# A change to a kernel

A Trainium2 kernel in raw Bass. Each change is traced through the code before it is run; then its result is given, and at the end why.

## The inputs

From the reference program:

~~~python
kernel_name = 'mk_recurrent_d1_jaxref_r4_88aa77'
~~~

The reference program's inputs, by name, type and shape:

~~~text
L0_attn_x_bld: float32 [4, 1024, 256]
L0_attn_Wq: float32 [256, 16, 64]
L0_attn_Wkv_down: float32 [256, 64]
L0_attn_Wk_up: float32 [64, 16, 64]
L0_attn_Wv_up: float32 [64, 16, 64]
L0_attn_Wout: float32 [16, 64, 256]
L0_ffn_wqkv: float32 [2, 256, 1536]
L0_ffn_q_scale: float32 [2, 64]
L0_ffn_k_scale: float32 [2, 64]
L0_ffn_wo: float32 [2, 512, 256]
L0_ffn_ln_g: float32 [2, 256]
L0_ffn_ln_b: float32 [2, 256]
L0_ffn_w1: float32 [2, 256, 1364]
L0_ffn_b1: float32 [2, 1364]
L0_ffn_w2: float32 [2, 682, 256]
L0_ffn_b2: float32 [2, 256]
~~~

## The kernel

This version passes the check below. Parts that the changes do not touch are left out, as marked.

~~~python
from contextlib import ExitStack
import itertools
import numpy as np
import concourse.bass as bass
from concourse import mybir
F32 = mybir.dt.float32
F32R = mybir.dt.float32r
ALU = mybir.AluOpType
ACT = mybir.ActivationFunctionType
AX_X = mybir.AxisListType.X
AX_XY = mybir.AxisListType.XY
P = 128
B, N, D = 4, 1024, 256
KD = D // P
NT = N // P
# ... lines 16 to 20 left out
TZ = 2
# ... lines 22 to 24 left out
DH = 64
LH = 8
LP = LH // 2
INNER = LH * DH
DEPTH = 2
# ... lines 30 to 33 left out
GH = 16
GP = GH // 2
# ... lines 36 to 39 left out
SQ = 32
def rows_of(j):
    return HW if j < HT - 1 else HREM
def rotary_tables():
# ... lines 44 to 50 left out
    scale = np.power(base[None, :], power[:, None]).astype(f)
# ... lines 52 to 54 left out
def semaphores(nc, ctx, prefix, names):
    return {n: ctx.enter_context(nc.semaphore(prefix + n)) for n in names.split()}
def clear(nc, sems):
    with nc.Block() as block:
        @block.gpsimd
        def _(pool):
            for sem in sems.values():
                pool.sem_clear(sem)
def forget(pool, sems):
    for sem in sems.values():
# ... lines 65 to 84 left out
def stage_front(nc, x, A, G, xnorm, turns, kept, ident, eps, small, wqkv, ps):
    (wqkv_d, q_scale, k_scale, wo, ln_g, ln_b, w1, b1, w2, b2, rot) = A
# ... lines 87 to 91 left out
    with ExitStack() as ctx:
        sb = lambda n, sh, dt=F32: ctx.enter_context(nc.sbuf_tensor(n, sh, dt))
        s = semaphores(nc, ctx, "f_", "x_in0 x_in1 x_in2 x_in3 stats moments dev rstd xn xnT copied load rot_in w_in0 w_in1 w_in2 w_in3 "
                       "whi wlo zero masked scaled tab tq tk turned g g_out o o_out g_in turns0 turns1 xn_out0 "
                       "xn_out1 xn_out2 xn_out3 gq go")
        late = "tab copied load g_out o_out whi wlo turns0 turns1 gq go xn_out0 xn_out1 xn_out2 xn_out3".split()
        over, last = ({n: sem for n, sem in s.items() if (n in late) == some} for some in (False, True))
# ... lines 99 to 117 left out
        NB = KD * NC
        with nc.Block() as block:
            @block.sync
            def _(sp):
                def tokens(b):
                    sp.dma_start(xtok[:, b, :, :], x[b].rearrange("(t p) d -> p t d", p=P)).then_inc(s[f"x_in{b}"], 16)
# ... lines 124 to 171 left out
            def _(dve):
                def moments(b):
                    dve.wait_ge(s[f"x_in{b}"], 16)
                    for t in range(NT):
                        dve.bn_stats(bst[:, b, t, :], xtok[:, b, t, :]).then_inc(s["stats"], 1)
                    for t in range(NT):
                        dve.wait_ge(s["stats"], NT * b + t + 1)
                        dve.bn_aggr(mv[:, b, t, :], bst[:, b, t, :]).then_inc(s["moments"], 1)
                def norms(b):
# ... lines 181 to 183 left out
                    for t in range(NT):
                        dve.tensor_scalar(xtok[:, b, t, :], xtok[:, b, t, :], mv[:, b, t, 0:1], rstd[:, b, t:t + 1],
                                          ALU.subtract, ALU.mult).then_inc(s["xn"], 1)
# ... lines 187 to 196 left out
                dve.tensor_scalar(qsc[:, :, 0, :], qsc[:, :, 0, :], 8.0, None, ALU.mult).then_inc(s["scaled"], 1)
# ... lines 198 to 208 left out
            def _(pool):
                pool.memset(mask[:, :], 0.0).then_inc(s["zero"], 1)
                pool.wait_ge(s["scaled"], 1)
# ... lines 212 to 229 left out
            def _(pe):
                def tokens(b):
                    for kt in range(KD):
                        for c in range(NC):
                            if b:
                                pe.wait_ge(s["copied"], NB * (b - 1) + kt * NC + c + 1)
                            for t in range(TC):
                                g = c * TC + t
                                pe.wait_ge(s["xn"], NT * b + g + 1)
# ... lines 239 to 281 left out
            def _(act):
                def deviations(b):
                    act.wait_ge(s["moments"], NT * (b + 1))
# ... lines 285 to 299 left out
                def queries():
                    for k in range(KD):
                        for a in range(2):
                            i = 2 * k + a
                            act.wait_ge(s["g"], i + 1)
                            act.activation(gq_s[:, k, :].rearrange("p (j a n) -> p j a n", j=GP, a=2)[:, :, a, :],
                                           ps[:, 4 + i, :].rearrange("p (j n) -> p j n", j=GP), ACT.Copy,
                                           scale=DH ** -0.5).then_inc(s["g_out"], 1)
# ... lines 308 to 325 left out
class Flow:
    PIECES, FIRST = 12, 4
    TILES = ("load", "split", "proj", "norm", "val", "turn", "scores", "share", "scale", "blocks", "move", "weigh", "divide")
# ... lines 329 to 359 left out
        at = self.DUE[engine][kind]
# ... lines 361 to 365 left out
    def events(self, engine):
        found = []
        for kind, at in self.DUE[engine].items():
            if kind == "bring":
                some = [(kind, n) for n in range(self.FIRST, DEPTH * self.PIECES)]
            else:
                some = [(kind, n) for n in range(self.T if kind in self.TILES else self.Q)]
                if isinstance(at, tuple):
                    some = [e + (i,) for e in some for i in range(len(at))]
# ... lines 375 to 378 left out
        self.bank, self.before = {}, {}
# ... lines 380 to 394 left out
def layers(nc, hold, ahead, A, small, wqkv_parts, turns, xnorm, mid, state, ident, ones, eps, ps):
    (wqkv, q_scale, k_scale, wo, ln_g, ln_b, w1, b1, w2, b2, rot) = A
    b1c, b2c, lg, lb, mask = (small[n] for n in ("b1", "b2", "lg", "lb", "mask"))
    flow = Flow()
    T, Q, PIECES, FIRST = flow.T, flow.Q, flow.PIECES, flow.FIRST
    H2, NV, NA, NP, HALF = DH // 2, 5, 3, 2, 3 * INNER // 2
    NB, MOVED = P // SQ, 16 * (P // SQ) ** 2
    with ExitStack() as ctx:
# ... lines 403 to 421 left out
        mx = sb("l_mx", [P, 2, 2, 4])
        sm = sb("l_sm", [P, 2, 2, 4])
        rl = sb("l_rl", [P, 2, 2, 4])
        PP = sb("l_pp", [P, NP, 4, 2 * P])
        BT = sb("l_bt", [P, NB, 2, 4, 2, SQ])
        PT = sb("l_pt", [P, 2, NB, 2, 4, 2, SQ])
# ... lines 428 to 452 left out
        heads = lambda ap: ap.rearrange("p k (h d) -> p k h d", h=LH)
# ... lines 454 to 486 left out
        with nc.Block() as block:
            @block.sync
            def _(sp):
                def load(g):
# ... lines 491 to 495 left out
                    if l:
                        sp.wait_ge(s["out"], 16 * ((g - B * NT) // TC + 1))
                    first = 1 if t == 0 else 0
                    sp.dma_start(xt[:, g % 2, 0, :], src[:, 0, t * P:(t + 1) * P]).then_inc(s[f"x_in{g % 2}"], 16)
                    sp.dma_start(xt[:, g % 2, 1, first:P], src[:, 1, t * P - 1 + first:(t + 1) * P - 1]
                                 ).then_inc(s[f"x_in{g % 2}"], 16)
# ... lines 502 to 521 left out
                def move(g):
                    sp.wait_ge(s["blocks"], 2 * (g + 1))
                    if g >= 2:
                        sp.wait_ge(s["pv"], g - 1)
                    for i in range(NB):
                        for j in range(NB):
                            sp.dma_start(PT[j * SQ:(j + 1) * SQ, g % 2, i, :, :, :, :],
                                         BT[i * SQ:(i + 1) * SQ, j, :, :, :, :]).then_inc(s[f"pt{g % 2}"], 16)
                def store(q):
# ... lines 531 to 554 left out
            def _(pe):
# ... lines 556 to 578 left out
                def scores(g, h, bank):
# ... lines 580 to 592 left out
                    last.then_inc(s["sc"], 1)
                def weigh(g, bank):
# ... lines 595 to 606 left out
                    last.then_inc(s["pv"], 1)
                def project(q, bank):
                    pe.wait_ge(s["clo"], TC * (q + 1))
                    if q % (B * NC) == 0:
                        pe.wait_ge(s["wlo"], cut(PIECES * (q // (B * NC)) + 5))
                    for m in range(KD):
                        f = slice(m * P, (m + 1) * P)
                        three(pe, ps[:, bank + m, :], [(Wo_hi[:, k, f], Wo_lo[:, k, f], ch[:, k, :], cl[:, k, :])
                                                       for k in range(LP)]).then_inc(s["wo"], 1)
# ... lines 616 to 681 left out
            def _(act):
                act.preload_act_table_set("natural_log_exp_and_others")
                def split(g):
                    act.wait_ge(s[f"x_in{g % 2}"], 32 * (g // 2 + 1))
                    act.wait_ge(s["xz"], g // NT + 1)
                    if g >= 2:
                        act.wait_ge(s["vp"], g - 1)
                        act.wait_ge(s["qk"], g - 1)
                    act.activation(xh[:, g % 2, :, :], xt[:, g % 2, :, :], ACT.Copy).then_inc(s["xhi"], 1)
# ... lines 691 to 695 left out
                def norms(g):
# ... lines 697 to 701 left out
                    act.activation(rn0[:, g % 2, :], lnq[:, g % 2, :], ACT.Exp, scale=-0.5).then_inc(s["rn0"], 1)
                def val(g, bank):
                    act.wait_ge(s["vp"], g + 1)
                    if g >= NV:
                        act.wait_ge(s["pv"], g - NV + 2)
                    act.activation(vv[:, g % NV, :], ps[:, bank, :], ACT.Copy).then_inc(s["v"], 1)
                def turn(g, bank):
                    act.wait_ge(s["turn"], g + 1)
                    if g >= 2:
                        act.wait_ge(s["sc"], 2 * (g - 1))
                    act.activation(Kh[:, both(g), :, :].rearrange("p i j n -> p i (j n)"), ps[:, bank:bank + 2, :],
                                   ACT.Copy).then_inc(s["qkhi"], 1)
                def exps(g, h, bank):
                    i, n = 2 * g + h, width(g)
                    if i >= NP:
                        act.wait_ge(s["blocks"], i - NP + 1)
                    if g >= 2:
                        act.wait_ge(s["rl"], i - 3)
                    for a in range(2):
                        for jj in range(2):
                            at = 2 * a + jj
                            act.wait_ge(s["mx"], 4 * i + 2 * a + 2)
                            act.activation(PP[:, i % NP, at, 0:n], ps[:, bank + a, jj * 2 * P:jj * 2 * P + n], ACT.Exp,
                                           bias=mx[:, g % 2, h, at:at + 1], scale=-1.0, accum_out=sm[:, g % 2, h, at:at + 1]
                                           ).then_inc(s["ex"], 1)
                def divide(g, bank):
                    act.wait_ge(s["pv"], g + 1)
                    if g // TC:
                        act.wait_ge(s["wo"], KD * (g // TC))
                    act.activation(ch[:, :, g % TC * P:(g % TC + 1) * P], ps[:, bank, :].rearrange("p (j q) -> p j q", j=LP),
                                   ACT.Copy).then_inc(s["chi"], 1)
# ... lines 733 to 737 left out
                def deviate(q, bank):
# ... lines 739 to 745 left out
                    act.activation(vr[:, :], vl[:, :], ACT.Exp, scale=-0.5).then_inc(s["vr"], 1)
# ... lines 747 to 762 left out
                def gate(q, j):
# ... lines 764 to 794 left out
            def _(dve):
                def bring(n):
                    l, p = n // PIECES, n % PIECES
                    dve.wait_ge(s[f"w_in{n % 2}"], landed(n))
                    if l:
                        sem, value = (("vp", B * NT) if p < 4 else ("wo", KD * B * NC) if p < 6 else
                                      ("upa", HT * B * NC) if p < 10 else ("dn", HT * B * NC))
                        dve.wait_ge(s[sem], value)
                        if p < 4:
                            dve.wait_ge(s["qk"], B * NT)
# ... lines 805 to 833 left out
                def largest(g, h, bank):
# ... lines 835 to 839 left out
                    dve.wait_ge(s["sc"], i + 1)
                    if g >= 2:
                        dve.wait_ge(s["ex"], 4 * (i - 3))
                    for a in range(2):
                        for jj in range(2):
                            at = 2 * a + jj
                            block_ = ps[:, bank + a, jj * 2 * P:jj * 2 * P + n]
                            dve.tensor_tensor_reduce(block_, block_, mk, -1.0, BIG, ALU.add, ALU.min,
                                                     mx[:, g % 2, h, at:at + 1]).then_inc(s["mx"], 1)
                def share(g, h):
                    i = 2 * g + h
                    dve.wait_ge(s["ex"], 4 * (i + 1))
                    if g >= 2:
                        dve.wait_ge(s["scaled"], i - 3)
                    dve.reciprocal(rl[:, g % 2, h, :], sm[:, g % 2, h, :]).then_inc(s["rl"], 1)
                def blocks(g, h):
                    i, n = 2 * g + h, width(g)
                    dve.wait_ge(s["scaled"], i + 1)
# ... lines 858 to 861 left out
                    dve.transpose(BT[:, :, h, :, 0:n // P, :].rearrange("p j a r q -> p a r j q"),
                                  PP[:, i % NP, :, 0:n].rearrange("p a (r j q) -> p a r j q", j=NB, q=SQ)
                                  ).then_inc(s["blocks"], 1)
                def divide(g, bank):
                    dve.wait_ge(s["chi"], g + 1)
                    cols = slice(g % TC * P, (g % TC + 1) * P)
                    dve.tensor_tensor(cl[:, :, cols], ps[:, bank, :].rearrange("p (j q) -> p j q", j=LP), ch[:, :, cols],
                                      ALU.subtract).then_inc(s["clo"], 1)
                def residual(q, bank):
                    dve.wait_ge(s["xw_in"], 16 * (q + 1))
                    for k in range(KD):
                        dve.wait_ge(s["wo"], KD * q + k + 1)
# ... lines 874 to 940 left out
            def _(pool):
                def split(g):
                    pool.wait_ge(s["xhi"], g + 1)
                    pool.tensor_tensor(xl[:, g % 2, :, :], xt[:, g % 2, :, :], xh[:, g % 2, :, :], ALU.subtract
                                       ).then_inc(s["xlo"], 1)
                    if g + 2 < T and leads(g + 2):
                        pool.wait_ge(s["xlo"], g + 1)
                        pool.memset(xt[:, g % 2, 1, 0:1], 0.0).then_inc(s["xz"], 1)
# ... lines 949 to 965 left out
                def scale(g, h):
                    i, n = 2 * g + h, width(g)
                    pool.wait_ge(s["rl"], i + 1)
                    view = PP[:, i % NP, :, 0:n]
                    pool.tensor_tensor(view, view, rl[:, g % 2, h, :].unsqueeze(2).to_broadcast([P, 4, n]), ALU.mult
                                       ).then_inc(s["scaled"], 1)
# ... lines 972 to 980 left out
                def gate(q, j):
# ... lines 982 to 986 left out
                pool.memset(BT[:, :, :, :, :, :], 0.0).then_inc(s["blank"], 1)
                for e in flow.program["pool"]:
                    if e[0] == "split":
                        split(e[1])
                    elif e[0] == "norm":
                        norms(e[1])
                    elif e[0] == "scale":
                        scale(e[1], e[2])
                    elif e[0] == "var":
                        deviate(e[1])
                    elif e[0] == "gate":
                        gate(e[1], e[2])
    return s
def stage_g(nc, s, over, first_in, room, x, kept, xnorm, state, out, ident, ps):
    with ExitStack() as ctx:
        sb = lambda n, sh, dt=F32: ctx.enter_context(nc.sbuf_tensor(n, sh, dt))
        two = lambda n, sh: (sb(n + "_hi", sh, F32R), sb(n + "_lo", sh, F32R))
        room(ctx)
        weights = two("g_wq", [P, KD, GH * DH]) + two("g_wo", [P, GP, D]) + two("g_wk", [P, KD, 2 * DH])
        consts = (sb("g_eye", [P, 2, P], F32R), sb("g_cut", [P, 2, P], F32R))
        attend_g(nc, s, over, first_in, x, xnorm, state, out, ident, ps, weights, consts)
# ... lines 1008 to 1013 stand in the diff
              "back": 30.91},
        "act": {"split_x": -31.25, "latent": -45.22, "values": -28.31, "query": -23.3, "exp": -3.37,
# ... lines 1016 to 1022 stand in the diff
               "weigh": ("act", "evacuate"), "wout": ("dve", "gate"), "back": ("dve", "back")}
    def __init__(self):
        self.units = [(b, t, r) for b in range(B) for c in range(NZ) for r in range(4 if c * TZ >= self.LONG else 2)
                      for t in range(c * TZ, (c + 1) * TZ)]
        self.pairs, self.first, self.start, now = [], [], [], 0.0
        self.chunk, self.used, self.heads = [None] * (Z + 1), {}, [0]
        for u, (b, t, r) in enumerate(self.units):
            z = (b * NT + t) // TZ
            if self.chunk[z] is None:
                self.chunk[z] = len(self.pairs)
            self.first.append(len(self.pairs))
            for p in range(self.count(u)):
# ... lines 1035 to 1037 left out
                self.heads.append(self.heads[-1] + self.wide(t))
                now += self.COST[t]
        self.first.append(len(self.pairs))
# ... lines 1041 to 1043 left out
        for k, (u, p) in enumerate(self.pairs):
            if self.units[u][1] in (4, 5):
                self.thirds[k] = len(self.thirds) + 1
        self.unit_of = [self.pairs[k][0] for k in self.chunk[:Z]] + [len(self.units)]
        K, U = len(self.pairs), len(self.units)
        heads = [(k, a) for k in range(K) for a in range(self.heads[k + 1] - self.heads[k])]
        apart = [(k, a) for k, a in heads if a == 0 or self.apart(k)]
        some = [(k, a) for k, a in heads if a == 0 or self.long(k)]
        events = {"scores": [e for k in range(K) for e in self.steps(k)], "share": [("share", k) for k in range(K)],
                  "exp": [("exp", k, a) for k, a in heads], "scale": [("scale", k) for k in range(K)],
                  "largest": [("largest", k, a) for k, a in apart], "blocks": [("blocks", k, a) for k, a in some],
                  "weigh": [("weigh", u, i) for u in range(U) for i in range(2 if self.units[u][1] else 1)],
                  "query": [("query", z, i) for z in range(Z) for i in range(GP // 2)],
                  "wout": [("wout", z, m) for z in range(Z) for m in range(KD)],
# ... lines 1058 to 1083 left out
    def rank(self, engine, event):
        kind, n = event[:2]
        at = self.RANK[engine][kind]
        if kind in ("scores", "share", "exp", "scale", "largest", "blocks"):
            return self.start[n] + at
        if kind in ("weigh", "evacuate", "divide", "move"):
            return self.start[self.first[n + 1] - 1] + at
        if kind in ("split_x", "latent", "values"):
            return self.start[self.chunk[n]] + at
        if kind == "query":
            return self.start[self.chunk[n]] + event[2] * (self.start[self.chunk[n + 1]] - self.start[self.chunk[n]]) / 4 + at
        if kind in ("xn", "f") or (kind == "gate" and engine == "act"):
            return self.start[self.chunk[2 * n]] + at
        return self.start[self.chunk[n + 1]] + at
    def cost(self, engine, event):
        kind, n = event[:2]
        if kind in ("scores", "share", "exp", "scale", "largest", "blocks"):
            t = self.units[self.pairs[n][0]][1]
            w, heads = (t + 1) * P, self.wide(t)
            if kind == "scores":
                parts = [256] * 3 if t in (4, 5) else [min(w - c, CH) for c in range(0, w, CH)]
                if len(event) > 2:
                    return 0.15 + 3 * (w / 2 / 2400 + 0.018) + 0.09 * event[2]
                return 0.1 + heads / 2 * (0.18 + sum(3 * (c / 2400 + (0.018 if c > P else 0.056)) for c in parts))
            return {"share": 0.12, "exp": 0.235 + 0.00084 * w, "scale": 0.06 + 0.00183 * w * heads}.get(
                kind, 0.08 + 0.00104 * w * (1 if (self.apart(n) if kind == "largest" else self.long(n)) else heads))
        if kind == "weigh":
            t = self.units[n][1]
            some = 1 if t == 0 else (t + 2) // 2 if event[2] == 0 else t + 1 - (t + 2) // 2
            return 0.1 + some * (0.44 if t >= self.LONG else 0.91)
# ... lines 1114 to 1121 stand in the diff
                ("pool", "split_x"): 1.25}.get((engine, kind), 0.6)
    LANDING = {"xn": 4.5, "f": 4.5, "x": 3.5, "store": 3.0, "move": 2.5}
    def needs(self, engine, event):
        kind, n = event[:2]
        out = []
        if kind in ("scores", "share", "exp", "scale", "largest", "blocks"):
            u, p = self.pairs[n]
            b, t, r = self.units[u]
            z = (b * NT + t) // TZ
            lead = u >= 2 and p == 0
            last = self.first[u - 1] - 1 if lead else None
            tail = lambda kind, k: (kind, k, 1 if self.long(k) else 0)
            end = lambda k: ("exp", k, self.wide(self.units[self.pairs[k][0]][1]) - 1)
            if kind == "scores" and len(event) > 2 and event[2]:
                out += [("pe", ("scores", n, 0))]
            elif kind == "scores":
                out += [("dve", ("query",) + divmod(self.query_of(u, p), GP // 2)), ("dve", ("latent", z))]
            elif kind == "largest":
# ... lines 1140 to 1142 left out
            elif kind == "exp":
                out += [("dve", ("largest", n, event[2] if self.apart(n) else 0))]
                if lead and event[2] == 0:
                    out += [("dve", tail("blocks", last)), ("dve", ("share", last))]
            elif kind == "share":
                out += [("act", end(n))] + ([("pool", ("scale", last))] if lead else [])
            elif kind == "scale":
                out += [("dve", ("share", n))]
# ... lines 1151 to 1164 stand in the diff
        elif kind == "evacuate":
            out += [("pe", ("weigh", n, 1 if self.units[n][1] else 0))] + ([("pool", ("divide", n - 2))] if n >= 2 else [])
        elif kind == "divide":
            b, t, r = self.units[n]
            z = (b * NT + t) // TZ
            out += [("act", ("evacuate", n))] + ([("pe", ("wout", z - 1, KD - 1))] if z else [])
        elif kind == "split_x":
            if engine == "pool":
                out += [("act", event)]
            else:
                out += [("sp", ("xn", n // 2))] if n >= 2 else []
                out += [("pe", ("latent", n - 1)), ("pe", ("query", n - 1, GP // 2 - 1))] if n else []
        elif kind == "latent":
            out += [("pool", ("split_x", n))] if engine == "pe" else [("pe", event)] if engine == "act" else [("act", event)]
            if engine in ("pe", "act") and n >= 2 * NZ and n % NZ == 0:
                out += [("pe", self.steps(self.chunk[n - NZ] - 1)[-1])]
        elif kind == "values":
            out += [("act", ("latent", n))] if engine == "pe" else [("pe", event)]
            if engine in ("pe", "act") and n >= 2 * NZ and n % NZ == 0:
                v = self.unit_of[n - NZ] - 1
                out += [("pe", ("weigh", v, 1))]
        elif kind == "query":
            out += [("pool", ("split_x", n))] if engine == "pe" else [("pe", event)] if engine == "act" else [("act", event)]
# ... lines 1188 to 1209 left out
        self.bank, self.before = {}, {}
        done, waiting, clock, at = {}, {}, {engine: 0.0 for engine in self.queues}, {}
        for engine, queues in self.queues.items():
# ... lines 1213 to 1268 left out
    def room(self, event, free, now):
        late = lambda some: max(now, *(free[i] for i in some)) if all(free[i] is not None for i in some) else None
        if event[0] != "scores":
            some = [i for i in range(8) if free[i] is not None]
# ... lines 1273 to 1293 left out
    def claim(self, event, banks, free, holder, until):
# ... lines 1295 to 1298 left out
        self.before[event] = list(dict.fromkeys(holder[i] for i in banks if holder[i]))
        self.bank[event] = banks if kind == "scores" else banks[0]
        for i, bank in enumerate(banks):
            if kind == "scores":
                heads = self.heads[n + 1] - self.heads[n]
                reader = ("act", ("exp", n, i if self.apart(n) else heads - 1))
            else:
                engine, name = self.READERS[kind]
                reader = (engine, (name, n) + (event[2:] if kind == "query" else ()))
            free[bank], holder[bank] = None, reader[1] if kind == "scores" else event
            until.setdefault(reader, []).append(bank)
def attend_g(nc, s, over, first_in, x, xnorm, state, out, ident, ps, weights, consts):
    Gh, Gl, Oh, Ol, Kh, Kl = weights
    eye, cut = consts
    plan = Plan()
    units, pairs, first = plan.units, plan.pairs, plan.first
    U, K, WIDE = len(units), len(pairs), 8 * CH
    CZ, NCU = TZ * P, 2
    with ExitStack() as ctx:
# ... lines 1318 to 1321 left out
        latV = sb("g_latV", [P, 2, NT, DH])
        qh, ql = two("g_q", [P, QS, 2, CZ])
        fT = sb("g_fT", [P, KD, CH])
        xtok = sb("g_xtok", [P, TZ, D])
        mx = sb("g_mx", [P, 2, 8])
        sm = sb("g_sm", [P, 2, 8])
        rl = sb("g_rl", [P, 2, 8])
        even = sb("g_pp", [P, WIDE])
        BT = sb("g_bt", [P, 2, 4, WIDE // 4])
        PT = sb("g_turned", [P, 2, 4, WIDE // 4])
        ctxu = sb("g_ctxu", [P, NCU, CH])
        ch, cl = two("g_ctx", [P, GP, CZ])
        kd, xn, odd, gq_s, go_s = first_in
        tri = ctxu[:, 0, :].rearrange("p (k n) -> p k n", k=4)
        late = "x_in f_in silu clo latlo v qlo ex ev wo prod back y out".split()
        past, last = ({n: sem for n, sem in s.items() if (n in late) == some} for some in (False, True))
        flat = ps[:, :, :].rearrange("p c n -> p (c n)")
        heads = plan.heads
        PP = (even[:, :], odd[:, :, :, :].rearrange("p n a c -> p (n a c)"))
        def keys(u):
            return (units[u][1] + 1) * P
        def probs(k, a, n=1):
            at = mine(k, a)
            return PP[pairs[k][0] % 2][:, at * keys(pairs[k][0]):(at + n) * keys(pairs[k][0])]
        def mine(k, a=0):
            u, p = pairs[k]
# ... lines 1348 to 1355 stand in the diff
            b, t, r = units[u]
            return (b * NT + t) // TZ, slice(t % TZ * P, (t % TZ + 1) * P)
        def scored(k, a):
            banks, n = plan.bank["scores", k], keys(pairs[k][0])
            if plan.long(k):
                at = banks[0] * CH + a * n
            else:
                at = banks[a % 2] * CH + a // 2 * n
# ... lines 1364 to 1367 left out
        def parts(k, a):
            at, n, out = scored(k, a)[1], keys(pairs[k][0]), [0]
            while out[-1] < n:
                step = CH - (at + out[-1]) % CH
                out.append(min(n, out[-1] + min(step, CH // 2 if len(plan.bank["scores", k]) == 3 else step)))
            return list(zip(out, out[1:]))
        done = {"latent": lambda z: ("latlo", z + 1), "values": lambda z: ("v", z + 1),
                "query": lambda z, i: ("qlo", GP // 2 * z + i + 1), "exp": lambda k, a: ("ex", heads[k] + a + 1),
                "weigh": lambda u, i: ("ev", u + 1), "wout": lambda z, m: ("prod", z + 1), "back": lambda z: ("y", z + 1)}
        with nc.Block() as block:
            @block.sync
            def _(sp):
                def load_xn(c):
                    sp.wait_ge(s["vt"], 2 * c)
                    sp.dma_start(xn[:, :, :], xnorm[c // NC, :, :, c % NC * CH:(c % NC + 1) * CH]).then_inc(s["xn_in"], 16)
                def load_gate(c):
                    if c:
                        sp.wait_ge(s["back"], 2 * c)
                    sp.dma_start(fT[:, :, :], state[c // NC, :, :, c % NC * CH:(c % NC + 1) * CH]).then_inc(s["f_in"], 16)
                def rows(z):
                    return slice(z * CZ % N, z * CZ % N + CZ)
                def load_x(z):
                    if z:
                        sp.wait_ge(s["out"], 16 * z)
                    sp.dma_start(xtok[:, :, :], x[z * CZ // N, rows(z)].rearrange("(t p) d -> p t d", p=P)
                                 ).then_inc(s["x_in"], 16)
                def move(u):
                    sp.wait_ge(s["blocks"], heads[first[u + 1]])
                    if u >= 2:
# ... lines 1397 to 1403 stand in the diff
                    sp.wait_ge(s["y"], z + 1)
                    sp.dma_start(out[z * CZ // N, rows(z)].rearrange("(t p) d -> p t d", p=P), xtok[:, :, :]
                                 ).then_inc(s["out"], 16)
                for e in plan.program["sp"]:
                    if e[0] == "xn":
                        load_xn(e[1])
                    elif e[0] == "f":
# ... lines 1411 to 1413 left out
                    elif e[0] == "move":
                        move(e[1])
                    elif e[0] == "store":
                        store(e[1])
                sp.wait_ge(s["out"], 16 * Z)
            @block.tensor
            def _(pe):
                def latent(z, bank):
                    pe.wait_ge(s["xlo"], z + 1)
                    pe.wait_ge(s["klo"], 2)
                    three(pe, ps[:, bank, 0:CZ], [(Kh[:, k, :], Kl[:, k, :], xnh[:, k, :], xnl[:, k, :])
                                                  for k in range(KD)]).then_inc(s["lat"], 1)
                def values(z, bank):
                    pe.wait_ge(s["latf"], z + 1)
                    for t in range(TZ):
                        last = pe.transpose(ps[:, bank, t * DH:(t + 1) * DH],
                                            xn[0:DH, 0, z % 2 * CZ + t * P:z % 2 * CZ + (t + 1) * P], ident[0:DH, 0:DH])
                    last.then_inc(s["vt"], 1)
                def query(z, i, bank):
# ... lines 1433 to 1441 left out
                def scores(k, banks):
# ... lines 1443 to 1448 left out
                    pe.wait_ge(s["qlo"], at + 1)
                    pe.wait_ge(s["latlo"], z + 1)
                    for jj in range(plan.wide(t) // 2):
                        j = jj if plan.wide(t) == 4 else p % 2
                        for m, own in enumerate(zip(parts(k, 2 * jj), parts(k, 2 * jj + 1))):
                            if len(banks) == 3 and m == 2:
                                pe.wait_ge(s["middle"], plan.thirds[k])
# ... lines 1456 to 1461 left out
                            if len(banks) == 3 and m == 5 - t:
                                last.then_inc(s["middle"], 1)
# ... lines 1464 to 1468 left out
                    last.then_inc(s["sc"], 1)
                def half(k, i):
                    u, p = pairs[k]
                    b, t, r = units[u]
                    z, tok = tile(u)
                    at, n = plan.query_of(u, p), keys(u)
                    if i == 0:
                        pe.wait_ge(s["qlo"], at + 1)
                        pe.wait_ge(s["latlo"], z + 1)
# ... lines 1478 to 1489 left out
                                last = pe.matmul(ps[:, banks[a], n // 2 - P + 64 * m:n // 2], eye[rows, m, :],
                                                 cut[rows, m, 64 * m:P], start=False, stop=(m == 1), skip_group_check=True)
                    if i == 1:
                        last.then_inc(s["sc"], 1)
                def weigh(u, i, bank):
                    b, t, r = units[u]
                    some = range(t + 1) if t == 0 else range((t + 2) // 2) if i == 0 else range((t + 2) // 2, t + 1)
# ... lines 1497 to 1502 stand in the diff
                        for a in range(2):
                            o = ps[64 * a:64 * a + 64, bank, 0:plan.size(u) // 2 * P].rearrange("p (h i q) -> p h i q", i=4, q=32)
                            last = pe.matmul(o, latV[:, b % 2, c, :], turned[:, :, a, c, :, :], start=(c == 0), stop=(c == t),
                                             skip_group_check=True)
                    if some[-1] == t:
                        last.then_inc(s["pv"], 1)
                def wout(z, m, bank):
                    pe.wait_ge(s["clo"], plan.unit_of[z + 1])
# ... lines 1511 to 1513 left out
                    three(pe, ps[:, bank, m * CZ:(m + 1) * CZ], [(Oh[:, j, f], Ol[:, j, f], ch[:, j, :], cl[:, j, :])
                                                                 for j in range(GP)]).then_inc(s["wo"], 1)
                def back(z, bank):
                    pe.wait_ge(s["prod"], z + 1)
                    for t in range(TZ):
# ... lines 1519 to 1521 left out
                    last.then_inc(s["back"], 1)
                for e in plan.program["pe"]:
# ... lines 1524 to 1526 left out
                    if e[0] == "latent":
                        latent(e[1], plan.bank[e])
# ... lines 1529 to 1543 left out
            def _(act):
# ... lines 1545 to 1551 left out
                def gate(c):
                    act.wait_ge(s["f_in"], 16 * (c + 1))
                    act.activation(fT[:, :, :], fT[:, :, :], ACT.Silu).then_inc(s["silu"], 1)
                    act.preload_act_table_set("natural_log_exp_and_others")
                def split_x(z):
                    act.wait_ge(s["xn_in"], 16 * (z // 2 + 1))
                    if z:
                        act.wait_ge(s["lat"], z)
                        act.wait_ge(s["q"], GP // 2 * z)
                    act.activation(xnh[:, :, :], xn[:, :, z % 2 * CZ:(z % 2 + 1) * CZ], ACT.Copy).then_inc(s["xhi"], 1)
                def latent(z, bank):
                    cols = slice(z * CZ % N, z * CZ % N + CZ)
                    act.wait_ge(s["lat"], z + 1)
                    if z >= 2 * NZ and z % NZ == 0:
                        act.wait_ge(s["sc"], plan.chunk[z - NZ])
                    act.activation(lath[:, z // NZ % 2, cols], ps[:, bank, 0:CZ], ACT.Copy).then_inc(s["lathi"], 1)
                    act.wait_ge(s["xlo"], z + 1)
                    act.activation(xn[0:DH, 0, z % 2 * CZ:(z % 2 + 1) * CZ], ps[0:DH, bank, 0:CZ], ACT.Copy
                                   ).then_inc(s["latf"], 1)
                def values(z, bank):
                    act.wait_ge(s["vt"], z + 1)
                    if z >= 2 * NZ and z % NZ == 0:
                        act.wait_ge(s["pv"], plan.unit_of[z - NZ])
# ... lines 1575 to 1577 left out
                def query(z, i, bank):
                    act.wait_ge(s["q"], GP // 2 * z + i + 1)
                    n = GP // 2 * z + i
                    if n >= QS:
                        act.wait_ge(s["sc"], plan.used[n - QS] + 1)
                    act.activation(qh[:, n % QS, :, :], ps[:, bank, :].rearrange("p (j n) -> p j n", j=2), ACT.Copy
                                   ).then_inc(s["qhi"], 1)
                def exps(k, a):
                    u, p = pairs[k]
                    act.wait_ge(s["mx"], heads[k] + a + 1)
# ... lines 1588 to 1590 left out
                    if u >= 2 and p == 0 and a == 0:
                        act.wait_ge(s["blocks"], heads[first[u - 1]])
                        act.wait_ge(s["rl"], first[u - 1])
                    at = mine(k, a)
                    to = probs(k, a).rearrange("p (i c) -> p i c", i=2) if plan.apart(k) else probs(k, a)
                    act.activation(to, both(k, a) if plan.apart(k) else scored(k, a)[0], ACT.Exp, bias=mx[:, u % 2, at:at + 1],
                                   accum_out=sm[:, u % 2, at:at + 1]).then_inc(s["ex"], 1)
                def move(u):
                    act.wait_ge(s["blocks"], heads[first[u + 1]])
                    if u >= 2:
                        act.wait_ge(s["pv"], u - 1)
                    for i in range(4):
                        for j in range(4):
                            if (i, j) in plan.ASIDE[units[u][1]]:
                                act.dma_start(PT[32 * j:32 * j + 32, u % 2, i, 0:run(u)],
                                              BT[32 * i:32 * i + 32, u % 2, j, 0:run(u)]).then_inc(s[f"own{u % 2}"], 16)
                def evacuate(u, bank):
                    act.wait_ge(s["pv"], u + 1)
                    if u >= NCU:
                        act.wait_ge(s["clo"], u - NCU + 1)
# ... lines 1611 to 1613 left out
                    act.activation(ctxu[:, u % NCU, 0:n], ps[:, bank, 0:n], ACT.Copy).then_inc(s["ev"], 1)
# ... lines 1615 to 1634 left out
            def _(dve):
# ... lines 1636 to 1662 left out
                def latent(z, bank):
                    cols = slice(z * CZ % N, z * CZ % N + CZ)
                    dve.wait_ge(s["latf"], z + 1)
                    dve.tensor_tensor(latl[:, z // NZ % 2, cols], ps[:, bank, 0:CZ], lath[:, z // NZ % 2, cols], ALU.subtract
                                      ).then_inc(s["latlo"], 1)
                def query(z, i, bank):
                    dve.wait_ge(s["qhi"], GP // 2 * z + i + 1)
                    n = (GP // 2 * z + i) % QS
                    dve.tensor_tensor(ql[:, n, :, :], ps[:, bank, :].rearrange("p (j n) -> p j n", j=2), qh[:, n, :, :], ALU.subtract).then_inc(s["qlo"], 1)
                def largest(k, a):
                    u, p = pairs[k]
                    dve.wait_ge(s["sc"], k + 1)
                    if u >= 2 and p == 0 and a == 0:
                        dve.wait_ge(s["ex"], heads[first[u - 1]])
                    if plan.apart(k):
                        at = mine(k, a)
                        dve.tensor_reduce(mx[:, u % 2, at:at + 1], both(k, a), AX_XY, ALU.max, negate=True
                                          ).then_inc(s["mx"], 1)
                    elif plan.long(k):
                        at, n = mine(k), keys(u)
                        pair = flat[:, scored(k, 0)[1]:scored(k, 0)[1] + 2 * n].rearrange("p (a n) -> p a n", a=2)
                        dve.tensor_reduce(mx[:, u % 2, at:at + 2], pair, AX_X, ALU.max, negate=True).then_inc(s["mx"], 2)
                    else:
                        n, at = plan.wide(units[u][1]), plan.bank["scores", k][0]
                        some = ps[:, at:at + 2, 0:n // 2 * keys(u)].rearrange("p a (j n) -> p a j n", n=keys(u))
                        to = mx[:, u % 2, mine(k):mine(k) + n].rearrange("p (j a) -> p a j", a=2)
                        dve.tensor_reduce(to, some, AX_X, ALU.max, negate=True).then_inc(s["mx"], n)
                def share(k):
                    u, p = pairs[k]
                    dve.wait_ge(s["ex"], heads[k + 1])
                    if u >= 2 and p == 0:
                        dve.wait_ge(s["scaled"], first[u - 1])
                    own = slice(mine(k), mine(k) + plan.wide(units[u][1]))
                    dve.reciprocal(rl[:, u % 2, own], sm[:, u % 2, own]).then_inc(s["rl"], 1)
                def blocks(k, a):
                    u, p = pairs[k]
                    n = 1 if plan.long(k) else plan.wide(units[u][1])
                    dve.wait_ge(s["scaled"], k + 1)
# ... lines 1701 to 1706 stand in the diff
                                  probs(k, a, n).rearrange("p (h r j q) -> p h r j q", r=R, j=4, q=32)).then_inc(s["blocks"], n)
                def gate(z, bank):
                    dve.wait_ge(s["silu"], z // 2 + 1)
                    dve.wait_ge(s["wo"], KD * (z + 1))
                    cols = slice(z % 2 * CZ, (z % 2 + 1) * CZ)
                    dve.tensor_tensor(fT[:, :, cols], ps[:, bank, :].rearrange("p (m n) -> p m n", m=KD), fT[:, :, cols],
                                      ALU.mult).then_inc(s["prod"], 1)
                def residual(z, bank):
                    dve.wait_ge(s["x_in"], 16 * (z + 1))
                    dve.wait_ge(s["back"], z + 1)
                    dve.tensor_tensor(xtok[:, :, :], ps[:, bank, :].rearrange("p (t d) -> p t d", t=TZ), xtok[:, :, :], ALU.add
                                      ).then_inc(s["y"], 1)
                products()
                for e in plan.program["dve"]:
                    if e[0] == "latent":
                        latent(e[1], plan.bank[e])
                    elif e[0] == "query":
                        query(e[1], e[2], plan.bank[e])
                    elif e[0] == "largest":
                        largest(e[1], e[2])
                    elif e[0] == "share":
                        share(e[1])
                    elif e[0] == "blocks":
                        blocks(e[1], e[2])
                    elif e[0] == "gate":
                        gate(e[1], plan.bank["wout", e[1], 0])
# ... lines 1733 to 1735 left out
            def _(pool):
# ... lines 1737 to 1741 left out
                def split_x(z):
                    pool.wait_ge(s["xhi"], z + 1)
                    pool.tensor_tensor(xnl[:, :, :], xn[:, :, z % 2 * CZ:(z % 2 + 1) * CZ], xnh[:, :, :], ALU.subtract
                                       ).then_inc(s["xlo"], 1)
                def scale(k):
                    u, p = pairs[k]
                    pool.wait_ge(s["rl"], k + 1)
                    n = plan.wide(units[u][1])
                    view = probs(k, 0, n).rearrange("p (a n) -> p a n", a=n)
                    pool.tensor_tensor(view, view, rl[:, u % 2, mine(k):mine(k) + n].unsqueeze(2).to_broadcast([P, n, keys(u)]),
                                       ALU.mult).then_inc(s["scaled"], 1)
                def divide(u):
                    z, tok = tile(u)
                    n = plan.size(u) // 2
                    j = slice(units[u][2] * n, (units[u][2] + 1) * n)
                    view = ctxu[:, u % NCU, 0:n * P].rearrange("p (j q) -> p j q", j=n)
                    pool.wait_ge(s["ev"], u + 1)
                    if z:
                        pool.wait_ge(s["wo"], KD * z)
# ... lines 1761 to 1766 stand in the diff
                    elif e == ("divide", 2):
                        divide(e[1])
                        forget(pool, over)
                    elif e[0] == "scale":
# ... lines 1771 to 1776 stand in the diff
def build(nc, x, Wq, Wkv_down, Wk_up, Wv_up, Wout, wqkv, q_scale, k_scale, wo, ln_g, ln_b, w1, b1, w2, b2,
          rot, out):
    dram = lambda n, sh: nc.dram_tensor(n, sh, F32).ap()
    xnorm, mid, state = (dram(n, [B, P, KD, N]) for n in ("xnorm", "mid", "state"))
    turns = dram("turns", [DEPTH, NT, P, 4 * DH])
    kept = dram("g_queries", [P, KD, GH * DH]), dram("g_outputs", [P, GP, D])
    with ExitStack() as ctx:
# ... lines 1784 to 1791 left out
        room = lambda some: some.enter_context(nc.sbuf_tensor("g_early", [P, 8 * CH + KD * CH + KD * DH], F32))
        staged = probs[:, :, :, :].rearrange("p n a c -> p (n a c)")
        gq_s = staged[:, 0:2 * GH * DH].rearrange("p (k n) -> p k n", k=KD)
        go_s = staged[:, 2 * GH * DH:4 * GH * DH].rearrange("p (j n) -> p j n", j=GP)
        with ExitStack() as layer:
            sb = lambda n, sh, dt=F32: layer.enter_context(nc.sbuf_tensor(n, sh, dt))
            parts = sb("l_wqkv_hi", [P, KD, 3 * INNER], F32R), sb("l_wqkv_lo", [P, KD, 3 * INNER], F32R)
            small = dict(b1=sb("l_b1", [P, DEPTH, 2, HT]), b2=sb("l_b2", [P, DEPTH, KD]), lg=sb("l_lg", [P, DEPTH, KD]),
                         lb=sb("l_lb", [P, DEPTH, KD]), mask=sb("l_mask", [P, 3 * P]))
# ... lines 1801 to 1807 stand in the diff
                     (gq_s, kept[0], gs["gq_in"]), (go_s, kept[1], gs["go_in"]))
            ls = layers(nc, ctx, ahead, A, small, parts, turns, xnorm, mid, state, ident, ones, eps, ps)
        stage_g(nc, gs, ls, (down, tokens, probs, gq_s, go_s), room, x, kept, xnorm, state, out, ident, ps)
_INS = ["L0_attn_x_bld", "L0_attn_Wq", "L0_attn_Wkv_down", "L0_attn_Wk_up", "L0_attn_Wv_up", "L0_attn_Wout",
        "L0_ffn_wqkv", "L0_ffn_q_scale", "L0_ffn_k_scale", "L0_ffn_wo", "L0_ffn_ln_g", "L0_ffn_ln_b",
        "L0_ffn_w1", "L0_ffn_b1", "L0_ffn_w2", "L0_ffn_b2"]
def kernel(**inputs):
    import numpy as _np
# ... lines 1816 to 1831 left out
~~~

## The check

Each version is built for the chip and then run in the instruction-level simulator with its race detector on. The run must end, and the outputs must be finite and agree with the reference within bounds. A version can fail by a data race, a semaphore race, a deadlock, NaN or inf, wrong values, a read of memory that it has not written, or a refusal by the build. The simulator fills memory that was never written with NaN and refuses most reads of bytes that still belong to an earlier tile. The race detector takes semaphore waits and drains, with what follows from them, as order. Queue order serves between TensorE's matmuls and transposes, except in the row-tile case below; on another engine it does not order a compute instruction's write after an earlier compute instruction's read, whatever the distance. It also counts as data races, when nothing orders them, two engines on one PSUM bank and 32-partition quadrant, reads included; two matmuls from different row tiles of one tiling mode into one bank and quadrant; and two Pool instructions in which different Q7 cores both read or both write the same 16 partitions, the cores being counted from each operand's start partition. A wait on an engine's compute instruction covers its earlier compute instructions. Most reads of SBUF or PSUM bytes last written under another tensor's name are refused, padding included.

## Change 1, to the kernel above

~~~diff
--- before.py
+++ after.py
@@ -1008,6 +1008,7 @@
 class Plan:
     LONG = NT // 2
     ASIDE = (((0, 0), (1, 1), (2, 2), (3, 3)),) * LONG + (((0, 0), (1, 1)),) * (NT - LONG)
+    BELOW = ((),) * LONG + (((2, 2), (3, 3)),) * (NT - LONG)
     COST = (3.471, 3.519, 2.419, 3.062, 4.333, 5.048, 2.885, 5.766)
     RANK = {
         "pe": {"latent": -47.88, "values": -29.05, "query": -34.61, "scores": -24.34, "weigh": 9.15, "wout": 44.86,
@@ -1016,7 +1017,7 @@
               "evacuate": 4.64, "gate": 1.21, "move": 0.23},
         "dve": {"latent": -16.34, "query": -43.2, "largest": 9.59, "share": -14.23, "blocks": 21.4, "gate": 24.02,
               "back": 1.84},
-        "pool": {"split_x": -30.64, "scale": -27.92, "divide": 13.5},
+        "pool": {"split_x": -30.64, "scale": -27.92, "divide": 13.5, "move": 0.0},
         "sp": {"xn": -28.83, "f": 20.74, "x": 17.94, "move": -3.85, "store": 40.5},
     }
     READERS = {"latent": ("dve", "latent"), "values": ("act", "values"), "query": ("dve", "query"),
@@ -1114,8 +1115,8 @@
         if kind in ("evacuate", "divide"):
             return (0.0009 if engine == "act" else 0.0035) * self.size(n) * P / 2 + 0.1
         if kind == "move":
-            aside = len(self.ASIDE[self.units[n][1]])
-            return 0.6 * (aside if engine == "act" else 16 - aside)
+            aside, below = len(self.ASIDE[self.units[n][1]]), len(self.BELOW[self.units[n][1]])
+            return {"act": 0.635 * aside, "pool": 1.0 * below, "sp": 0.635 * (16 - aside - below)}[engine]
         return {("pe", "latent"): 0.8, ("pe", "values"): 0.3, ("pe", "query"): 1.5, ("pe", "wout"): 2.85, ("pe", "back"): 0.5,
                 ("act", "split_x"): 0.5, ("act", "latent"): 0.8, ("act", "values"): 0.2, ("act", "query"): 0.5,
                 ("act", "gate"): 3.6, ("dve", "latent"): 0.4, ("dve", "query"): 0.6, ("dve", "gate"): 0.65, ("dve", "back"): 0.65,
@@ -1151,14 +1152,14 @@
             else:
                 out += [("pool", ("scale", n))]
                 if lead and event[2] == 0:
-                    out += [("sp", ("move", u - 2)), ("act", ("move", u - 2))]
+                    out += [(some, ("move", u - 2)) for some in ("sp", "act", "pool")]
         elif kind == "move":
             k = self.first[n + 1] - 1
             out += [("dve", ("blocks", k, 1 if self.long(k) else 0))]
             out += [("pe", ("weigh", n - 2, 1 if self.units[n - 2][1] else 0))] if n >= 2 else []
         elif kind == "weigh":
             b, t, r = self.units[n]
-            out += [("sp", ("move", n)), ("act", ("move", n)), ("act", ("values", (b * NT + t) // TZ))]
+            out += [(some, ("move", n)) for some in ("sp", "act", "pool")] + [ ("act", ("values", (b * NT + t) // TZ))]
             ago = self.units[max(n - 2, 0)]
             z = (ago[0] * NT + ago[1]) // TZ
             out += [("pe", ("wout", z - 1, KD - 1))] if z else []
@@ -1348,8 +1349,10 @@
             return p * plan.wide(units[u][1]) + a
         def kept(u):
             return sum(len(plan.ASIDE[units[v][1]]) for v in range(u % 2, u + 1, 2))
+        def below(u):
+            return sum(len(plan.BELOW[units[v][1]]) for v in range(u % 2, u + 1, 2))
         def moved(u):
-            return 16 * (u // 2 + 1) - kept(u)
+            return 16 * (u // 2 + 1) - kept(u) - below(u)
         def run(u):
             return plan.size(u) * keys(u) // 4
         def tile(u):
@@ -1397,7 +1400,7 @@
                         sp.wait_ge(s["pv"], u - 1)
                     for i in range(4):
                         for j in range(4):
-                            if (i, j) not in plan.ASIDE[units[u][1]]:
+                            if (i, j) not in plan.ASIDE[units[u][1]] + plan.BELOW[units[u][1]]:
                                 sp.dma_start(PT[32 * j:32 * j + 32, u % 2, i, 0:run(u)],
                                              BT[32 * i:32 * i + 32, u % 2, j, 0:run(u)]).then_inc(s[f"pt{u % 2}"], 16)
                 def store(z):
@@ -1497,6 +1500,8 @@
                     if i == 0:
                         pe.wait_ge(s[f"pt{u % 2}"], 16 * moved(u))
                         pe.wait_ge(s[f"own{u % 2}"], 16 * kept(u))
+                        if below(u):
+                            pe.wait_ge(s[f"sub{u % 2}"], 16 * below(u))
                         pe.wait_ge(s["v"], tile(u)[0] + 1)
                     turned = PT[:, u % 2, :, 0:run(u)].rearrange("p i (h a r q) -> p h a r i q", a=2, r=t + 1, q=32)
                     for c in some:
@@ -1701,6 +1706,8 @@
                     if u >= 2 and p == 0 and a == 0:
                         dve.wait_ge(s[f"pt{u % 2}"], 16 * moved(u - 2))
                         dve.wait_ge(s[f"own{u % 2}"], 16 * kept(u - 2))
+                        if below(u - 2):
+                            dve.wait_ge(s[f"sub{u % 2}"], 16 * below(u - 2))
                     R = units[u][1] + 1
                     to = BT[:, u % 2, :, 0:run(u)].rearrange("p j (h r q) -> p h r j q", r=R, q=32)
                     dve.transpose(to[:, mine(k, a):mine(k, a) + n],
@@ -1761,6 +1768,15 @@
                     pool.tensor_copy(ch[:, j, tok], view).then_inc(s["chi"], 1)
                     pool.wait_ge(s["chi"], u + 1)
                     pool.tensor_tensor(cl[:, j, tok], view, ch[:, j, tok], ALU.subtract).then_inc(s["clo"], 1)
+                def move(u):
+                    pool.wait_ge(s["blocks"], heads[first[u + 1]])
+                    if u >= 2:
+                        pool.wait_ge(s["pv"], u - 1)
+                    for i in range(4):
+                        for j in range(4):
+                            if (i, j) in plan.BELOW[units[u][1]]:
+                                pool.dma_start(PT[32 * j:32 * j + 32, u % 2, i, 0:run(u)],
+                                               BT[32 * i:32 * i + 32, u % 2, j, 0:run(u)]).then_inc(s[f"sub{u % 2}"], 16)
                 for e in plan.program["pool"]:
                     if e[0] == "split_x":
                         split_x(e[1])
@@ -1771,6 +1787,8 @@
                         scale(e[1])
                     elif e[0] == "divide":
                         divide(e[1])
+                    elif e[0] == "move" and plan.BELOW[units[e[1]][1]]:
+                        move(e[1])
                 pool.wait_ge(s["clo"], len(units))
                 forget(pool, past)
         clear(nc, last)
@@ -1801,7 +1819,7 @@
             A = (wqkv, q_scale, k_scale, wo, ln_g, ln_b, w1, b1, w2, b2, rot)
             stage_front(nc, x, A, (Wq, Wkv_down, Wk_up, Wv_up, Wout), xnorm, turns, kept, ident, eps, small, parts, ps)
             gs = semaphores(nc, ctx, "g_", "kd_in gq_in go_in khi klo ghi glo ohi olo zero tri eye cut silu xn_in x_in f_in xhi xlo "
-                                    "lat lathi latf latlo vt v q qhi qlo sc middle mx ex rl scaled blocks pt0 pt1 own0 own1 pv ev chi clo wo "
+                                    "lat lathi latf latlo vt v q qhi qlo sc middle mx ex rl scaled blocks pt0 pt1 own0 own1 sub0 sub1 pv ev chi clo wo "
                                     "prod back y out")
             ahead = ((down[:, :, :], Wkv_down.rearrange("(k p) c -> p k c", p=P), gs["kd_in"]),
                      (tokens[:, :, :], xnorm[0, :, :, 0:CH], gs["xn_in"]),
~~~

### Trace

1. The hunks, in order.
- `BELOW` is a new tuple of 8 entries: empty for t 0–3, `((2, 2), (3, 3))` for t 4–7.
- `RANK["pool"]` gains `"move": 0.0`.
- `cost` gives a move 0.635 per block on act and sp, and 1.0 on pool.
- `needs` makes `blocks` and `weigh` depend on the moves of sp, act and pool.
- `below(u)` is a new running count, and `moved(u)` subtracts it.
- The sp `move` skips the blocks in `BELOW`.
- `weigh` on pe and `blocks` on dve gain a wait on `sub{u%2}`.
- Pool gains `move(u)`, with DMAs from `BT` to `PT`, and a dispatch branch.
- `gs` gains `sub0` and `sub1`.

2. Do the three queues cover all 16 blocks once? For t = 0–3, `ASIDE` has (0,0),(1,1),(2,2),(3,3) and `BELOW` is empty: act 4, sp 12, pool 0. For t = 4–7, act has (0,0),(1,1), pool has (2,2),(3,3), and sp skips `plan.ASIDE[...] + plan.BELOW[...]`, leaving 12. Both operands of that sum are tuples of pairs, so the `in` test works. Each sum is 16.

3. Do the totals agree? `moved(u)` is `16 * (u // 2 + 1) - kept(u) - below(u)`.
- First trip, u = 0 (t = 0): 16 − 4 − 0 = 12, which matches 12 sp DMAs on `pt0`.
- A batch has chunks t 0–1 and 2–3 with 2 values of r each, so 8 short units (u 0–7), then t 4–7 with 4 values of r each, 16 long units (u 8–23).
- Middle trip, u = 8: parity 0 has units 0, 2, 4, 6, 8. `kept` is 4·4 + 2 = 18, `below` is 2, and `moved` is 80 − 20 = 60 = 5·12. The wait on `sub0` is for 32, from two DMAs of 16.
- u = 9: the same on `sub1`.
- Last unit, u = 95: parity 1 has 48 units, 16 short and 32 long. `kept` is 64 + 64 = 128, `below` is 64, `moved` is 768 − 192 = 576 = 48·12. The `sub1` wait is for 1024 = 64·16.

The counts agree.

4. Can a wait on `sub` be met by increments of a later unit? The Trainium skill's DMA page warns that two DMAs in flight on one semaphore can fill each other's count, and that only the full increment means the data landed. Unit 8 has two DMAs on `sub0`, and pe waits for both, 32. Unit 10's DMAs come from pool's `move(10)`, after `pool.wait_ge(s["pv"], u - 1)` = 9. `pv` reaches 9 when `weigh` of unit 8 completes, and that pe code had already passed its wait of 32. The other waiter is dve in `blocks` of unit 10, with `16 * below(u - 2)` = 32. Pool's `move(10)` needs `blocks` at `heads[first[11]]`, which includes unit 10's transposes, issued behind that dve wait. So both waits precede the next increments.

5. What of a short unit after long ones, u = 24 (batch 1, t = 0)? `below(24)` = `below(22)` = 16, so the wait is for 256, a value already reached. The next increments on `sub0` come from unit 32, whose `pv` wait is 31, later than unit 24's weigh. The `if below(u)` guard only skips the time before unit 8, when nothing was issued: for u = 8 dve evaluates `below(6)` = 0 and skips, with no pool reader of that `BT` slot yet.

6. Are `PT` and `BT` accesses ordered?
- `BT` read by pool: `pool.wait_ge(s["blocks"], heads[first[u + 1]])` covers all transposes of u.
- `BT` overwritten at u + 2: dve waits `pt`, `own` and now `sub` before the first transpose; later ones follow it in dve program order after the wait.
- `PT` written by pool while pe reads unit u − 2: closed by the `pv` wait.
- `PT` write after write where the (2,2) block passes from act (unit 6) to pool (unit 8): pe waits `own0` before weighing unit 6, its completion raises `pv` to 7, and pool waits for 7. From unit 22's pool write to unit 24's act write, pe waits `sub0` at 16·16 = 256, and act waits `pv` 23.
- `PT` read by pe: the `sub` wait sits in the `i == 0` branch; the matmuls with i = 1 follow on the same queue.

7. Are the operands legal from Pool? Source and destination are SBUF, both F32, so no cast and no transpose; partitions 64–95 to 64–95 and 96–127 to 96–127. Rows are contiguous runs of `run(u)` elements, at most `WIDE // 4` = 1024 fp32, 4 KiB. The DMA page lets plain copies issue from GpSimd. A DMA has 32 rows, far below the descriptor limits that the Trainium skill names. The starvation by dve's two-port modes that the SBUF page warns of delays such a DMA and does not change its data.

8. Can pool's new place in the order deadlock? Pool runs in order, and `move(u)` blocks it until `blocks` of u finish, which need `scale` of u on pool itself. `needs` for a move has `("dve", ("blocks", k, ...))` with k the last pair of u, and blocks need `("pool", ("scale", n))`, so the plan puts that scale first. The `pv` wait is matched by `("pe", ("weigh", n - 2, 1 ...))`. On the other side `blocks` lists `("pool", ("move", u - 2))` and `weigh` lists `("pool", ("move", n))`. Every new wait has an edge, so an order that the plan emits meets them all. Short units' pool moves emit nothing and cost 0.

9. Does pool's queue hold "move" events at all? `rank` and `cost` accept the kind for "pool", and `RANK["pool"]` has the key. The lines that build `self.queues` are left out; the printed lines show only that act and sp carry "move" in `RANK` as pool now does. No failure can be read from them.

10. Are the new semaphores cleared in order? `late` does not name `sub0` or `sub1`, so they fall in `past`, cleared after `pool.wait_ge(s["clo"], len(units))`. The last `clo` follows `ev`, `pv`, and the pe waits on `sub0` (unit 94) and `sub1` (unit 95) at full totals, so all increments precede the clear. The dve waits precede `blocks` increments that pool itself waits on. `forget(pool, over)` after divide 2 touches only the layer names. Two more semaphores are a small growth.

11. Weighing. No fault was found. The riskiest new access is pool's write of `PT` for unit u against pe's reads for u − 2, closed by `pool.wait_ge(s["pv"], u - 1)`, with the landing closed by `pe.wait_ge(s[f"sub{u % 2}"], 16 * below(u))`. The remaining doubt is the left-out queue construction of the plan. The forecast is that the version passes.

Verdict before the run: it passes the check (chance of passing: 85 in 100).

### Result

The version failed with a semaphore race.

~~~text
SemaphoreRace: Pool (I-34007) drains, which waits for semaphore $179  to reach 1024, the software DGE's count for the DMAs it queued on it, but the semaphore is at 0 after being decremented or cleared by Pool (I-33990) without a dma_reset: on hardware Pool is still waiting (dma_reset the semaphore before clearing it).
~~~

## Trying a fix

The message says that a drain on Pool (I-34007) waits for $179 to reach 1024, the count that the software DGE kept for the DMAs queued on it, but Pool's earlier instruction I-33990 had put it back to 0. Only `move` of change 1 is printed as issuing DMAs from Pool. Each parity has 32 long units with two DMAs of 16, so `sub0` and `sub1` both end at 32 * 2 * 16 = 1024; $179 is likely one of them. Neither is in `late`, so `forget(pool, past)` clears both (likely by `sem_clear`, its body being left out), while the DGE's count stays. A repair can reset the DGE's count for both, after all increments and before the clear. The line after the last `clo` wait is that place.

~~~diff
--- before.py
+++ after.py
@@ -1791,4 +1791,6 @@
                         move(e[1])
                 pool.wait_ge(s["clo"], len(units))
+                for name in ("sub0", "sub1"):
+                    pool.dma_reset(range(s[name].num, s[name].num + 1))
                 forget(pool, past)
         clear(nc, last)
~~~

The last `clo` follows pe's waits for 1024 on both semaphores, so every DMA has landed when the count is reset, and the later drain has nothing left to wait for. `dma_reset` takes a range of semaphore numbers, so each semaphore gets a range of one. The main risk is the name `num` for a semaphore's number, which no printed line shows. A second fault that the drain hid is less likely, since the trace's waits and totals hold. Chance of passing: 78 in 100.

The patched version passed the check.

The pass bears out that resetting both counts before the clear cures the fault; the patched version was not run on a chip. Nothing of the change is given up. The body of `forget` was a guess. The code that places the drains is not printed.

## Why change 1 failed

The message gives the rule that decides the case: this Pool drain waits for a semaphore that software-DGE DMAs raise to reach the count of the DMAs queued on it, and here the clear without `dma_reset` did not lower that count. Before the change, the printed block moves were issued by `sp.dma_start` and `act.dma_start`, so clearing `pt0`, `pt1`, `own0` and `own1` on Pool left no such count behind.

On a chip, the message says that Pool is still waiting, which is a hang. No run on a chip shows it.

The trace in hindsight. Step 10 went wrong. It saw that `sub0` and `sub1` "fall in `past`, cleared after `pool.wait_ge(s["clo"], len(units))`" and argued that all increments come before the clear. That order holds, but the step took it as all that a clear needs. It did not ask what Pool itself still expects of a semaphore that its own DMAs raise.

The printed code showed where to look. Step 7 checked `pool.dma_start` only for operands, descriptor limits and delay, although the Trainium skill's DMA page assigns DMAs issued from GpSimd to the software DGE. `forget(pool, past)` stands at the end of Pool's program, with no `dma_reset` printed before it.

The counts in steps 3 to 6 hold. Step 11's doubt about the plan's queues was not what failed, and the patched version leaves the plan as the change made it.

To carry over. When a change moves DMAs onto Pool's queue, check where the semaphore that they raise is cleared: under the rule in this message, a clear without a `dma_reset` before it fails if a later Pool drain still waits for the old count, even after every increment has landed.
